# A change to a kernel

A Trainium2 kernel in raw Bass. Each change is traced through the code before it is run; then its result is given, and at the end why.

## The inputs

From the reference program:

~~~python
kernel_name = 'mk_gnn_ffn_d2_gnn_r32_93c08c'
~~~

The reference program's inputs, by name, type and shape:

~~~text
x: float32 [3125, 256]
src: int32 [50000]
dst: int32 [50000]
edge_attr_3: float32 [50000, 3]
L0_gnn_Wp1: float32 [256, 256]
L0_gnn_bp1: float32 [256]
L0_gnn_Wm1: float32 [256, 512]
L0_gnn_bm1: float32 [256]
L0_gnn_Wm2: float32 [256, 512]
L0_gnn_bm2: float32 [256]
L0_gnn_Wm3: float32 [256, 512]
L0_gnn_bm3: float32 [256]
L0_gnn_ln2_g: float32 [256]
L0_gnn_ln2_b: float32 [256]
L0_gnn_ln3_g: float32 [256]
L0_gnn_ln3_b: float32 [256]
L0_ffn_Wg: float32 [256, 8]
L0_ffn_bg: float32 [8]
L0_ffn_W1: float32 [8, 256, 1024]
L0_ffn_b1: float32 [8, 1024]
L0_ffn_W2: float32 [8, 1024, 256]
L0_ffn_b2: float32 [8, 256]
L1_gnn_W: float32 [256, 256]
L1_gnn_a_src: float32 [8, 32]
L1_gnn_a_dst: float32 [8, 32]
L1_gnn_edge_W: float32 [256, 3]
L1_gnn_edge_b: float32 [256]
L1_gnn_bias: float32 [256]
L1_ffn_gate_w: float32 [256, 16]
L1_ffn_gate_b: float32 [16]
L1_ffn_w1: float32 [16, 256, 512]
L1_ffn_w2: float32 [16, 256, 512]
L1_ffn_w3: float32 [16, 512, 256]
~~~

## The kernel

This version passes the check below. Parts that the changes do not touch are left out, as marked.

~~~python
from contextlib import ExitStack, contextmanager
import concourse.bass as bass
from concourse import mybir
ALU = mybir.AluOpType
ACT = mybir.ActivationFunctionType
AX = mybir.AxisListType
F32 = mybir.dt.float32
BF16 = mybir.dt.bfloat16
I32 = mybir.dt.int32
U32 = mybir.dt.uint32
P = 128
N = 3125
# ... lines 13 to 17 left out
D = 256
H = 8
HD = D // H
# ... lines 21 to 23 left out
TILES = 416
# ... lines 25 to 34 left out
    def __init__(self, eng, sem, at=0):
# ... lines 36 to 88 left out
    g.before = g.sb("before", [P, 1])
# ... lines 90 to 95 left out
def constants(g):
    nc = g.nc
    g.ident = g.sb("ident", [P, P])
# ... lines 99 to 104 left out
    g.ramp = g.sb("ramp", [P, P])
# ... lines 106 to 112 left out
    with nc.Block() as block:
        @block.gpsimd
        def _(pool):
            pool.memset(g.ident[:], 0.0).then_inc(zero_done, 1)
# ... lines 117 to 120 left out
            pool.affine_select(out=g.head_of[:, 0:D].rearrange("p (h d) -> p h d", h=H),
                               in_=g.head_of[:, 0:D].rearrange("p (h d) -> p h d", h=H), compare_op=ALU.not_equal, fill=1.0,
                               base=0, pattern=[[-1, H], [0, HD]], channel_multiplier=1)
            pool.affine_select(out=g.head_of[:, D:], in_=g.head_of[:, D:], compare_op=ALU.not_equal, fill=1.0,
                               base=0, pattern=[[-1, H]], channel_multiplier=1)
            pool.affine_select(out=g.ident[:], in_=g.ident[:], compare_op=ALU.not_equal, fill=1.0,
# ... lines 127 to 129 left out
            pool.iota(g.ramp[:], pattern=[[1, P]], base=0, channel_multiplier=0,
# ... lines 131 to 140 left out
        def _(dve):
            dve.wait_ge(tri_done, 2)
            dve.memset(g.onesb[:], 1.0)
            dve.tensor_copy(g.identb[:], g.ident[:])
            dve.tensor_copy(g.belowb[:], g.below[:])
            dve.wait_ge(ramp_done, 1)
            dve.tensor_scalar(g.node_base[:], g.ramp[:], float(NB), None, ALU.mult)
            dve.tensor_copy(g.rampb[:], g.ramp[:])
# ... lines 149 to 157 left out
class LayerWeights:
# ... lines 159 to 188 left out
        for at in range(0, self.PLANES, 32):
# ... lines 190 to 198 left out
    def turn_first(self, pe, ps, turned):
        for k in range(2):
            for o in range(2):
                end = pe.transpose(ps[:, k, o * P:(o + 1) * P], self.raw[self.FIRST][:, o, k * P:(k + 1) * P],
                                   self.g.ident[:])
# ... lines 204 to 209 left out
    def load_later(self, act):
# ... lines 211 to 213 left out
        for j, n in enumerate(("a_src", "a_dst")):
            for h in range(H):
                at = h * HD
                act.dma_start(self.by_head[at % P:at % P + HD, at // P, j * H + h:j * H + h + 1],
                              w["L1_gnn_" + n][h, :].unsqueeze(1), allow_slow_non_contiguous=True)\
                   .then_inc(self.vectors, 16)
        pairs = [(g.row[n][:], w[n].rearrange("(a n) -> a n", a=1)) for n in self.ROWS]
        pairs += [(g.wide[n][:], w[n].rearrange("(a n) -> a n", a=1).broadcast_to([P, D])) for n in self.SPREAD]
        for n, (matrix, bias) in self.gates.items():
            pairs += [(g.w[n][:], matrix.rearrange("(k p) e -> p k e", p=P)),
                      (g.wide[n][:], bias.rearrange("(a n) -> a n", a=1).broadcast_to([P, matrix.shape[1]]))]
        for j in range(9):
            pairs += [(g.encode_raw[3 * j:3 * j + 3, :], w["L1_gnn_edge_W"].rearrange("o f -> f o"))]
        pairs += [(g.encode_raw[27:30, :], w["L1_gnn_edge_b"].rearrange("(a n) -> a n", a=1).broadcast_to([3, D]))]
# ... lines 228 to 230 left out
    def copy_later(self, act):
        g = self.g
        for j, (n, k) in enumerate(self.blocks):
            act.wait_ge(self.turned, j + 1)
            out, turned = g.w[n][:, k, 0:D], self.ps[j % 2][:, 0:D]
            if n == "L1_gnn_W":
                out = g.w[n][:, k, 0:D + H].rearrange("p (h l) -> p h l", h=H)[:, :, 0:HD]
# ... lines 238 to 242 left out
        act.copy(g.w["L1_gnn_W"][:, :, HD:D + H:HD + 1], folded[:, :, 1, :]).then_inc(self.copied, 1)
    def turn_later(self, pe):
        pe.wait_ge(self.loaded, 16 * len(self.LATER))
        for j, (n, k) in enumerate(self.blocks):
            if j >= 2:
                pe.wait_ge(self.copied, j - 1)
            for o in range(2):
                end = pe.transpose(self.ps[j % 2][:, o * P:(o + 1) * P], self.raw[n][:, o, k * P:(k + 1) * P],
                                   self.g.ident[:])
# ... lines 252 to 260 left out
class EdgeCount:
# ... lines 262 to 282 left out
    def hot(self, dve, n):
# ... lines 284 to 287 left out
        dve.tensor_tensor(self.hot_a[:, h, :, :], self.part_b[:, cols].unsqueeze(2).broadcast_to([P, U, P]),
                          self.g.rampb[:].unsqueeze(1).broadcast_to([P, U, P]), ALU.is_equal).then_inc(self.hot_done, 1)
        dve.tensor_tensor(self.hot_b[:, h, :, :], self.col_b[:, cols].unsqueeze(2).broadcast_to([P, U, NB]),
                          self.g.rampb[:, 0:NB].unsqueeze(1).broadcast_to([P, U, NB]),
                          ALU.is_equal).then_inc(self.hot_done, 1)
# ... lines 293 to 312 left out
class NodeCount:
    U = 7
    HALVES = EC // U
    def __init__(self, g, ctx):
# ... lines 317 to 319 left out
        self.step, self.hot = sb("step", [P, 2, self.U, P], BF16), sb("hot", [P, 2, self.U, NB], BF16)
# ... lines 321 to 334 left out
    def steps(self, act, n):
# ... lines 336 to 340 left out
        for u in range(U):
            last = act.activation(self.step[:, n % 2, u, :], self.g.ramp[:], ACT.Sign,
                                  bias=self.part[:, U * n + u:U * n + u + 1], scale=1.0)
        last.then_inc(self.stepped, 1)
    def hots(self, dve, n):
# ... lines 346 to 350 left out
        dve.tensor_tensor(self.hot[:, n % 2, :, :], self.col_b[:, U * n:U * (n + 1)].unsqueeze(2).broadcast_to([P, U, NB]),
                          self.g.rampb[:, 0:NB].unsqueeze(1).broadcast_to([P, U, NB]),
                          ALU.is_equal).then_inc(self.hot_done, 1)
    def add_up(self, pe, ps):
        U, g = self.U, self.g
        for n in range(self.HALVES):
            pe.wait_ge(self.hot_done, n + 1)
            pe.wait_ge(self.stepped, n + 1)
            for u in range(U):
                end = pe.matmul(ps[:, 0:NB], self.step[:, n % 2, u, :], self.hot[:, n % 2, u, :],
# ... lines 361 to 382 left out
class Tiles:
    QUART = TILES // 4
    def __init__(self, g):
        self.g = g
        g.tile_src = g.sb("tile_src", [P, TILES], I32)
        g.tile_node = g.sb("tile_node", [P, TILES])
# ... lines 389 to 417 left out
    def windows_act(self, act):
# ... lines 419 to 424 left out
        act.dma_start(self.ends[0:self.QUART, :], self.upto[P - 1:P - 1 + P * (NB - 1):P].rearrange("(a n) -> a n", a=1)
                      .broadcast_to([self.QUART, NB - 1]), allow_slow_non_contiguous=True).then_inc(self.ends_loaded, 16)
# ... lines 427 to 431 left out
        act.dma_start(self.windows[1:EC, 5 * P:5 * P + 1], self.linear[0, P - 1:EPAD - 1:P].unsqueeze(1),
# ... lines 433 to 456 left out
    def windows_dve(self, dve):
# ... lines 458 to 460 left out
        ch.link(dve.scalar_tensor_tensor(out=self.ends[q, :], in0=self.ends[q, :], scalar=1.0, in1=g.ramp[q, 0:NB - 1],
                                         op0=ALU.add, op1=ALU.add))
        ch.link(dve.tensor_tensor(self.past[q], self.index[q, :].unsqueeze(2).broadcast_to([self.QUART, 4, NB - 1]),
                                  self.ends[q, :].unsqueeze(1).broadcast_to([self.QUART, 4, NB - 1]), ALU.is_ge))
# ... lines 465 to 467 left out
        ch.link(dve.tensor_scalar(self.node[:], g.ramp[:, 0:NB], g.first_node[:, 0:1], None, ALU.add))
# ... lines 469 to 489 left out
        self.goes_wide, self.row, self.end = sb("goes_wide", [P, 4, P]), sb("row", [P, 4]), sb("end", [P, 2, 4])
# ... lines 491 to 494 left out
    def tables_dve(self, dve):
        g, q, n = self.g, slice(0, self.QUART), self.QUART
        ch = self.ch = Chain(dve, self.chain)
        W = g.edge_window
        dst, before = W[q, :, 0:P], W[q, :, 5 * P]
        dve.wait_ge(self.q.sem, self.q.at(64))
        ch.link(dve.tensor_scalar(self.first_node[q], self.block[q], float(P), None, ALU.mult))
        ch.link(dve.tensor_tensor(self.local[q], dst, self.first_node[q].unsqueeze(2).broadcast_to([n, 4, P]), ALU.subtract))
# ... lines 503 to 512 left out
        ch.link(dve.tensor_tensor(self.comes[q], W[q, :, 0], before, ALU.is_equal))
        ch.mark(dve.tensor_tensor(self.comes[q], self.comes[q], self.within[q, :, 0], ALU.mult))
        ch.link(dve.tensor_tensor(self.one[q], self.local[q, :, 0], self.local[q, :, P - 1], ALU.is_equal))
# ... lines 516 to 522 left out
        dve.tensor_tensor(self.goes_wide[q], g.ones[q].unsqueeze(1).broadcast_to([n, 4, P]),
                          self.goes[q].unsqueeze(2).broadcast_to([n, 4, P]), ALU.mult).then_inc(self.goes_ready, 1)
# ... lines 525 to 533 left out
    def take_dve(self, dve):
# ... lines 535 to 540 left out
        dve.tensor_copy(by_tile(g.tile_node), turned()).then_inc(self.taken, 1)
        dve.wait_ge(self.turned, 3)
        dve.tensor_scalar(by_tile(g.goes_on), turned(), -1.0, BIG, ALU.add, ALU.mult).then_inc(self.taken, 1)
    def tables_pe(self, pe):
# ... lines 545 to 547 left out
        for k in range(4):
            end = pe.transpose(out(k), g.edge_window[0:n, k, P:2 * P], g.ident[0:n, 0:n])
        end.then_inc(self.turned, 1)
        pe.wait_ge(self.taken, 1)
        for k in range(4):
            end = pe.transpose(out(k), self.local[0:n, k, :], g.ident[0:n, 0:n])
# ... lines 554 to 556 left out
        for k in range(4):
            end = pe.matmul(out(k), self.goes_wide[0:n, k, :], g.ident[0:n, 0:n], start=True, stop=True)
# ... lines 559 to 570 left out
def prologue(g, src, dst, attr, x, w, weights_ctx, table):
# ... lines 572 to 586 left out
    with ExitStack() as ctx:
# ... lines 588 to 590 left out
        with ExitStack() as load_ctx:
# ... lines 592 to 598 left out
            with nc.Block() as block:
                @block.sync
                def _(sp):
                    sp.wait_ge(filled, 3)
                    load_rows(sp, dst_i, dst, 1, dst_loaded)
                    for a, b in ((0, 112), (112, P - 1)):
                        sp.dma_start(next_i[a:b, :], dst[(a + 1) * EC:b * EC + 1:EC].unsqueeze(1),
                                     allow_slow_non_contiguous=True).then_inc(dst_loaded, 16)
                        sp.dma_start(before_i[a + 1:b + 1, :], dst[(a + 1) * EC - 1:b * EC:EC].unsqueeze(1),
# ... lines 608 to 678 left out
def place_edges(g, ctx):
# ... lines 680 to 709 left out
    with nc.Block() as block:
        @block.tensor
        def _(pe):
            unsorted = pe.value_load(g.unsorted[0:1, 0:1], min_val=0, max_val=1)
            with pe.If(unsorted > 0):
                counting.add_up(pe, ps_count)
                pe.wait_ge(start_ready, 1)
                pe.matmul(ps_seen[:, 0:NB], g.ident[:], start[:], start=True, stop=True).then_inc(seen_ready, 1)
                def step(c, k, last=False):
                    hot, hot_col = hot_a[:, k, :], hot_b[:, k, :]
                    pe.wait_ge(turned_copied, c + 1)
                    pe.transpose(ps_hotT[:, k % 2, 0:P], hot, g.identb[:]).then_inc(turned, 1)
# ... lines 722 to 731 left out
                    pe.matmul(ps_seen[:, 0:NB], hot, hot_col, start=False, stop=True,
# ... lines 733 to 756 left out
        def _(dve):
            unsorted = dve.value_load(g.unsorted[0:1, 0:1], min_val=0, max_val=1)
            with dve.If(unsorted > 0):
                counting.split(dve)
                for n in range(counting.HALVES):
                    counting.hot(dve, n)
# ... lines 763 to 768 left out
                with dve.Fori(0, ROUNDS) as i:
                    dve.wait_ge(seen_ready, U * i + 1)
                    dve.tensor_tensor(hot_a[:], part_base[:, ds(U * i, U)].unsqueeze(2).broadcast_to([P, U, P]),
                                      g.node_base[:].unsqueeze(1).broadcast_to([P, U, P]), ALU.is_equal).then_inc(hot_ready, 1)
                    dve.tensor_tensor(hot_b[:], col[:, ds(U * i, U)].unsqueeze(2).broadcast_to([P, U, NB]),
                                      g.ramp[:, 0:NB].unsqueeze(1).broadcast_to([P, U, NB]), ALU.is_equal)\
# ... lines 775 to 815 left out
def first_layer(g, x_loaded, first_loaded, table):
# ... lines 817 to 828 left out
    with ExitStack() as ctx:
# ... lines 830 to 838 left out
        with nc.Block() as block:
            @block.vector
            def _(dve):
# ... lines 842 to 871 left out
                ch.mark(dve.tensor_tensor(keep[:, 1:EC], dst[:, 1:EC], dst[:, 0:EC - 1], ALU.is_equal))
                ch.link(dve.tensor_tensor(goes_on[:], dst[:, EC - 1:EC], g.before[:], ALU.is_equal))
                ch.mark(dve.tensor_scalar(g.keep_neg[:], keep[:], -1.0, BIG, ALU.add, ALU.mult))
                ch.mark(dve.tensor_scalar(goes_on_row[:], g.ones[:], goes_on[:, 0:1], None, ALU.mult))
                ch.mark(dve.tensor_scalar(in_first[:], dst, dst[:, 0:1], None, ALU.is_equal))
                ch.link(dve.tensor_tensor(g.carry_in_neg[:], dst[:, 0:1], g.before[:], ALU.is_equal))
# ... lines 878 to 909 left out
            def _(pe):
                pe.wait_ge(first_loaded, 64)
                weights.turn_first(pe, ps_w, weights_turned)
                def turn(b):
# ... lines 914 to 916 left out
                    for j in range(2):
                        end = pe.transpose(ps_t[:, b % BANKS, j * P:(j + 1) * P], g.cur[:, b, j * P:(j + 1) * P], g.ident[:])
# ... lines 919 to 935 left out
                pe.matmul(ps_w[:, 0, 0:P], goes_on_row[:], g.ident[:], start=True, stop=True).then_inc(cont_turned, 1)
# ... lines 937 to 1016 left out
def pool_layer(g, name, table, states, x, weights, bias, product, residual, out, next_table=None, moments=False, first=False, windows=False, tables=False):
# ... lines 1018 to 1043 left out
    with ExitStack() as ctx:
# ... lines 1045 to 1061 left out
        with nc.Block() as block:
# ... lines 1063 to 1191 left out
            def _(pe):
                def turn(b):
                    if b >= 2:
                        pe.wait_ge(x_copied, b - 1)
                    for j in range(2):
                        end = pe.transpose(ps_x[:, b % 2, j * P:(j + 1) * P], x[:, b, j * P:(j + 1) * P], g.ident[:])
# ... lines 1198 to 1218 left out
                for j in range(2):
                    end = pe.transpose(ps_t[:, j * P:(j + 1) * P], state[:, (EC - 1) % U, j * P:(j + 1) * P], g.ident[:])
                end.then_inc(turned, 1)
                pe.wait_ge(carried, 1)
                for j in range(2):
                    end = pe.transpose(ps_c[:, j * P:(j + 1) * P], runs[:, j, 0:P], g.ident[:])
                end.then_inc(turned, 1)
                def turn_best(b):
# ... lines 1227 to 1229 left out
                    for j in range(2):
                        end = pe.transpose(ps_x[:, b % BANKS, j * P:(j + 1) * P], best[:, b % R, j * P:(j + 1) * P], g.ident[:])
# ... lines 1232 to 1268 left out
def dense(g, name, x, weights, width, out, table=None, relu_bias=None, x_table=None):
# ... lines 1270 to 1274 left out
    with ExitStack() as ctx:
# ... lines 1276 to 1278 left out
        with nc.Block() as block:
            @block.tensor
            def _(pe):
                def turn(b):
                    if b >= BANKS:
                        pe.wait_ge(copied, b - BANKS + 1)
                    for j in range(2):
                        last = pe.transpose(ps_t[:, b % BANKS, j * P:(j + 1) * P], x[:, b, j * P:(j + 1) * P], g.ident[:])
# ... lines 1287 to 1334 left out
def attention(g, name, table, states, x, bias):
    nc = g.nc
    B, PAIRS, QUADS = 8, 4, 2
    BATCHES = TILES // B
    W, A, L = D + 2 * H, D + H, HD + 1
    QUART, SLOTS = TILES // 4, 3 * B
# ... lines 1341 to 1346 left out
    expanded, prod_done, reduced, scored, scores_turned = (sem("expanded"), sem("prod_done"), sem("reduced"), sem("scored"),
                                                           sem("scores_turned"))
    scan_chain, argued, raised, tops_cut, back_turned, parts_in = (sem("scan_chain"), sem("argued"), sem("raised"),
                                                                   sem("tops_cut"), sem("back_turned"), sem("parts_in"))
    weighed, hot_built, summed, evicted = sem("weighed"), sem("hot_built"), sem("summed"), sem("evicted")
    states_stored = [sem(f"states_stored{k}") for k in range(2)]
    to_dve, to_pe, to_act, to_pool, tail, used_rows = (sem("to_dve"), sem("to_pe"), sem("to_act"), sem("to_pool"),
                                                       sem("tail"), sem("used_rows"))
    ends_turned, joined, share_chain, argued_chain = sem("ends_turned"), sem("joined"), sem("share_chain"), sem("argued_chain")
    got = g.dma_counts[0:6]
    ends_got, firsts_got, firsts_stored = g.dma_counts[6], g.dma_counts[7], g.dma_counts[8]
    last_got = g.dma_counts[0:2 * R]
    quads = TILES // 4
    at_quad = lambda k: (got[k % 6], 64 * (k // 6 + 1))
    for k in range(6):
        got[k].made = 64 * len(range(k, quads, 6))
    ends_got.made, firsts_got.made, firsts_stored.made = 64, 64, 64
    states_v = states.rearrange("(t j) f -> j t f", j=P)
    slots = lambda first, n: slice(first % SLOTS, first % SLOTS + n)
    with ExitStack() as ctx:
        sb = lambda n, s, d=F32: g.sb(name + "_" + n, s, d, ctx)
        rows = sb("rows", [P, NB, A])
        at_src = sb("at_src", [P, SLOTS, W])
        spread = sb("spread", [P, 2, B * P])
        nodes = sb("nodes", [P, 2, B * P], BF16)
        stack = sb("stack", [30, 2, B * P], BF16)
        flags = sb("flags", [B * H, 2, 2, P + 1])
        score = sb("score", [P, 2, B, H])
        flat = lambda tile: tile[:].rearrange("p b f -> p (b f)")
        cur, new, spare = flat(g.cur), flat(g.new), g.edge_flat[:]
        state = cur[:, 0:2 * B * W].rearrange("p (s t f) -> p s t f", s=2, t=B)
        hot = cur[:, 2 * B * W:2 * B * W + 4 * 4 * P].rearrange("p (s t j) -> p s t j", s=4, t=4)
        part = new[:, 0:4 * PARTS * W].rearrange("p (s t f) -> p s t f", s=PARTS, t=4)
        prod = sb("prod", [P, 4, A])
        renc = spare[:, 0:4 * A].rearrange("p (s t f) -> p s t f", s=2, t=2)
        runs64 = spare[0:B * H, 4 * A:4 * A + P]
        arg64 = spare[0:B * H, 4 * A + P:4 * A + 2 * P]
        tops64 = spare[0:B * H, 4 * A + 2 * P:4 * A + 3 * P]
        back64 = spare[0:B * H, 4 * A + 3 * P:4 * A + 5 * P].rearrange("p (a e) -> p a e", a=2)
        by_head = lambda ap: ap.rearrange("p t (h l) -> p t h l", h=H)
        by_8 = at_src[0:H, B:SLOTS, :].rearrange("p t f -> p (t f)")
        top_8, top_runs = by_8[:, 0:TILES], by_8[:, TILES:2 * TILES + 1]
        args8 = by_8[:, 2 * TILES + 1:4 * TILES + 1].rearrange("p (a t) -> p a t", a=2)
        faded = by_8[:, 4 * TILES + 1:6 * TILES + 1].rearrange("p (a t) -> p a t", a=2)
        ends_t = cur[:, 0:3 * TILES].rearrange("p (j t) -> p j t", j=3)
        sum_runs = cur[:, 3 * TILES:6 * TILES + 3].rearrange("p (j t) -> p j t", j=3)
        carry = new[0:QUART, 0:4 * A].rearrange("p (c f) -> p c f", c=4)
        share = new[:, 4 * A:4 * A + R * D].rearrange("p (r f) -> p r f", r=R)
        small = new[:, 4 * A + R * D:4 * A + R * D + 8 * 4 * H]
        join = small[:, 0:4 * 4 * H].rearrange("p (z a c h) -> p z a c h", z=2, a=2, c=4)
        carry_top = small[:, 4 * 4 * H:5 * 4 * H].rearrange("p (c h) -> p c h", c=4)
        both_top = small[:, 5 * 4 * H:6 * 4 * H].rearrange("p (c h) -> p c h", c=4)
        per_head = small[:, 6 * 4 * H:6 * 4 * H + R * H].rearrange("p (r h) -> p r h", r=R)
        ps_e = g.ps(name + "_e", [P, 512], ctx=ctx)
# ... lines 1401 to 1406 stand in the diff
                table_v = table.rearrange("(q j) f -> j q f", j=P)
                for q in range(0, NB, R):
                    sp.dma_start(rows[:, q:q + R, :], table_v[:, q:q + R, 0:A]).then_inc(rows_loaded, 16)
                sp.wait_ge(ready, 3)
                def load(i):
                    k = i % 2
                    cols = slice(B * P * i, B * P * (i + 1))
                    if i >= 2:
                        sp.wait_ge(spread_built, i - 1)
                    sp.dma_start(nodes[:, k, :], g.tile_nodes[cols].rearrange("(a n) -> a n", a=1).broadcast_to([P, B * P]))\
                      .then_inc(nodes_in[k], 16)
                    if i >= 2:
                        sp.wait_ge(encoded, PAIRS * (i - 1))
                    for j in range(3):
                        sp.dma_start(stack[9 * j:9 * j + 9, k, :], g.tile_attr[:, cols]).then_inc(stack_in[k], 16)
                    if i >= 2:
                        sp.wait_ge(tops_cut, i - 1)
                    sp.dma_start(flags[:, k, :, 0:P], g.tile_flags[B * i:B * (i + 1)].rearrange("t h a e -> (t h) a e"))\
                      .then_inc(flags_in[k], 16)
                def store(i):
                    sp.wait_ge(evicted, B * (i + 1))
                    sp.dma_start(states_v[:, B * i:B * (i + 1), :], state[:, i % 2, :, :]).then_inc(states_stored[i % 2], 16)
                for i in range(BATCHES + 4):
                    if i < BATCHES:
                        load(i)
                    if i >= 4:
                        store(i - 4)
                for k in range(2):
                    sp.wait_ge(states_stored[k], 16 * len(range(k, BATCHES, 2)))
            @block.gpsimd
            def _(pool):
                for t in range(TILES):
                    if t >= SLOTS and t % 4 == 0:
                        pool.wait_ge(weighed, (t - SLOTS) // 4 + 1)
                    pool.indirect_dma_start(
                        out=at_src[:, t % SLOTS, :], out_offset=None, in_=table,
                        in_offset=bass.IndirectOffsetOnAxis(ap=g.tile_src[:, t:t + 1], axis=0))\
                        .then_inc(at_quad(t // 4)[0].sem, 16)
                pool.wait_ge(weighed, quads)
                for k in range(2):
                    pool.wait_ge(states_stored[k], 16 * len(range(k, BATCHES, 2)))
                for index, to, q in ((g.row_last, 0, ends_got), (g.row_first, 4, firsts_got)):
                    for k in range(4):
                        pool.indirect_dma_start(
                            out=at_src[0:QUART, to + k, :], out_offset=None, in_=states,
                            in_offset=bass.IndirectOffsetOnAxis(ap=index[0:QUART, k:k + 1], axis=0)).then_inc(q.sem, 16)
                pool.wait_ge(to_pool, 1)
                for k in range(4):
                    pool.indirect_dma_start(
                        out=states, in_=at_src[0:QUART, 4 + k, :], in_offset=None,
                        out_offset=bass.IndirectOffsetOnAxis(ap=g.row_first[0:QUART, k:k + 1], axis=0)).then_inc(firsts_stored.sem, 16)
                pool.wait_ge(firsts_stored.sem, firsts_stored.at(64))
                for b in range(NB):
                    i, k = b // R, b % R
                    if i >= 2 and k == 0:
                        pool.wait_ge(used_rows, i - 1)
                    pool.indirect_dma_start(
                        out=at_src[:, 8 + R * (i % 2) + k, :], out_offset=None, in_=states,
                        in_offset=bass.IndirectOffsetOnAxis(ap=g.sum_row[:, b:b + 1], axis=0))\
                        .then_inc(last_got[b % (2 * R)].sem, 16)
            @block.tensor
            def _(pe):
                def front(p, blocks):
                    i, j = p // PAIRS, p % PAIRS
                    if j == 0:
                        pe.wait_ge(stack_in[i % 2], 48 * (i // 2 + 1))
                        pe.wait_ge(spread_built, i + 1)
                    if p >= 1:
                        pe.wait_ge(enc_taken, p)
                    for t in range(2):
                        at = P * (2 * j + t)
                        end = pe.matmul(ps_e[:, t * D:(t + 1) * D], stack[:, i % 2, at:at + P], g.encode[:], start=True, stop=True)
                    end.then_inc(encoded, 1)
                    if p >= 2:
                        pe.wait_ge(prod_done, p - 1)
                    for t in range(2):
                        at = P * (2 * j + t)
                        end = pe.matmul(ps_h[:, 2 * (p % 2) + t, 0:A], spread[:, i % 2, at:at + P],
                                        rows[:, ds(blocks[2 * j + t], 1), :].rearrange("p a f -> p (a f)"), start=True, stop=True)
                    end.then_inc(expanded, 1)
                def turn_scores(i):
                    pe.wait_ge(scored, i + 1)
                    if i >= 1:
                        pe.wait_ge(parts_in, QUADS * i)
                    pe.transpose(ps_b[0:B * H, 0:P], score[:, i % 2, :, :].rearrange("p t h -> p (t h)"), g.ident[:])\
                      .then_inc(scores_turned, 1)
# ... lines 1493 to 1500 stand in the diff
                        pe.wait_ge(weighed, k + 1)
                        pe.wait_ge(hot_built, k + 1)
                    for t in range(4 * k + 2 * half, 4 * k + 2 * half + 2):
                        if t >= 2:
                            pe.wait_ge(evicted, t - 1)
                        pe.matmul(ps_sum[:, t % 2, 0:W], hot[:, k % 4, t % 4, :], part[:, k % PARTS, t % 4, :],
                                  start=True, stop=True).then_inc(summed, 1)
                pe.wait_ge(rows_loaded, 16 * (NB // R))
                for s in range(BATCHES + 3):
                    if s < BATCHES:
                        _, blocks = nc.values_load_multi_w_load_instructions(
                            g.tile_block[0:1, B * s:B * (s + 1)], engines=[mybir.EngineType.PE], min_val=0, max_val=NB - 1,
                            skip_runtime_bounds_check_because="a count of 24 comparisons")
                    if s < BATCHES:
                        front(PAIRS * s, blocks)
                        front(PAIRS * s + 1, blocks)
                    if 1 <= s <= BATCHES:
                        turn_scores(s - 1)
                    if s >= 3:
                        sums(QUADS * (s - 3), 0)
# ... lines 1521 to 1534 stand in the diff
                cut = [(0, P), (P, P), (2 * P, H)]
                for k in range(4):
                    end = pe.transpose(ps_b[0:H, n * k:n * (k + 1)], at_src[0:n, k, A:W], g.ident[0:n, 0:n])
                end.then_inc(to_dve, 1)
                for j, (at, m) in enumerate(cut):
                    for k in range(4):
                        end = pe.transpose(ps_h[0:m, j, n * k:n * (k + 1)], at_src[0:n, k, at:at + m], g.ident[0:n, 0:n])
                end.then_inc(ends_turned, 1)
                pe.wait_ge(to_pe, 2)
                pe.wait_ge(evicted, TILES)
                for a, place in ((0, (ps_sum[:, 0, :], ps_sum[:, 1, :], ps_e)), (1, (ps_h[:, 0, :], ps_h[:, 1, :], ps_h[:, 2, :]))):
                    for j, (at, m) in enumerate(cut):
                        end = pe.matmul(place[j][0:m, 0:TILES], g.head_of[:, at:at + m], faded[:, a, :], start=True, stop=True)
                    end.then_inc(to_dve, 1)
                pe.wait_ge(to_pe, 4)
                for k in range(4):
                    end = pe.transpose(ps_b[0:n, H * k:H * (k + 1)], top_runs[:, k:TILES:4], g.ident[0:H, 0:H])
                end.then_inc(to_dve, 1)
                for k in range(4):
                    for j, (at, m) in enumerate(cut):
                        end = pe.transpose(ps_h[0:n, k, at:at + m], sum_runs[0:m, j, k:TILES:4], g.ident[0:m, 0:m])
                end.then_inc(to_dve, 1)
            @block.scalar
            def _(act):
                act.preload_act_table(ACT.Exp)
                act.wait_ge(ready, 2)
                def positive(p):
                    act.wait_ge(encoded, p + 1)
                    if p >= 2:
                        act.wait_ge(prod_done, p - 1)
                    act.activation(by_head(renc[:, p % 2, :, :])[:, :, :, 0:HD],
                                   ps_e[:].rearrange("p (t h l) -> p t h l", t=2, h=H), ACT.Relu).then_inc(enc_taken, 1)
                def raise_scores(i):
                    act.wait_ge(argued, i + 1)
                    if i >= 1:
                        act.wait_ge(back_turned, i)
                    act.activation(back64[:, 0, :], arg64, ACT.Exp).then_inc(raised, 1)
                def send_parts(i):
                    act.wait_ge(back_turned, i + 1)
# ... lines 1574 to 1582 stand in the diff
                        i = t // B
                        if i >= 2 and t % B == 0:
                            act.wait_ge(states_stored[i % 2], 16 * (i // 2))
                        act.copy(state[:, i % 2, t % B, :], ps_sum[:, t % 2, 0:W]).then_inc(evicted, 1)
                for s in range(BATCHES + 3):
                    if s < BATCHES:
                        positive(PAIRS * s)
                        positive(PAIRS * s + 1)
                    if s >= 3:
                        evict(QUADS * (s - 3), 0)
                    if 1 <= s <= BATCHES:
                        raise_scores(s - 1)
                    if s >= 3:
                        evict(QUADS * (s - 3), 1)
                    if s < BATCHES:
                        positive(PAIRS * s + 2)
                    if s >= 3:
# ... lines 1600 to 1609 stand in the diff
                by_tile = lambda ap: ap.rearrange("p (c t) -> p t c", c=4)
                for j, m in ((0, P), (1, P), (2, H)):
                    act.copy(ends_t[0:m, j, :].rearrange("p (t c) -> p t c", c=4), by_tile(ps_h[0:m, j, 0:TILES])).then_inc(tail, 1)
                act.wait_ge(tail, 3)
                act.sem_inc(to_pe, 1)
                act.wait_ge(to_act, 1)
                act.activation(faded[:], args8[:], ACT.Exp).then_inc(to_pe, 1)
                act.wait_ge(to_act, 2)
                act.activation(join[0:QUART, 1, :, :, :], join[0:QUART, 0, :, :, :], ACT.Exp).then_inc(joined, 1)
            @block.vector
            def _(dve):
                dve.memset(renc[:].rearrange("p s t (h l) -> p (s t h) l", h=H)[:, :, HD:L], 1.0).then_inc(ready, 1)
                dve.memset(stack[:], 1.0).then_inc(ready, 1)
                dve.memset(flags[:, :, :, P:P + 1], -BIG).then_inc(ready, 1)
                dve.tensor_tensor(x[:], x[:], bias.unsqueeze(1).broadcast_to([P, NB, D]), ALU.add).then_inc(ready, 1)
                dve.wait_ge(ready, 4)
                def build_spread(i):
                    dve.wait_ge(nodes_in[i % 2], 16 * (i // 2 + 1))
                    if i >= 2:
                        dve.wait_ge(expanded, PAIRS * (i - 1))
                    dve.tensor_scalar(spread[:, i % 2, :], nodes[:, i % 2, :], g.part_index[:, 0:1], None, ALU.is_equal)\
                       .then_inc(spread_built, 1)
                def product(p):
                    dve.wait_ge(expanded, p + 1)
                    dve.wait_ge(enc_taken, p + 1)
                    j = 2 * (p % 2)
                    if j == 0 and p >= 2:
                        dve.wait_ge(reduced, p // 2)
                    dve.tensor_tensor(prod[:, j:j + 2, :], ps_h[:, j:j + 2, 0:A], renc[:, p % 2, :, :], ALU.mult).then_inc(prod_done, 1)
                def reduce_quad(k):
                    dve.wait_ge(prod_done, 2 * (k + 1))
                    dve.tensor_reduce(score[:, k // 2 % 2, 4 * (k % 2):4 * (k % 2) + 4, :],
                                      by_head(prod[:]), AX.X, ALU.add).then_inc(reduced, 1)
                def finish_scores(i):
                    dve.wait_ge(reduced, QUADS * (i + 1))
                    for k in range(QUADS * i, QUADS * (i + 1)):
                        q, upto = at_quad(k)
                        dve.wait_ge(q.sem, q.at(upto))
                    s = score[:, i % 2, :, :]
                    ch = Chain(dve, scan_chain, 2 * i)
                    if i >= 1:
                        ch.sync()
                    ch.mark(dve.tensor_tensor(s, s, at_src[:, slots(B * i, B), A:W], ALU.add))
                    dve.wait_ge(scan_chain, 2 * i + 1)
                    dve.scalar_tensor_tensor(out=s, in0=s, scalar=0.2, in1=s, op0=ALU.mult, op1=ALU.max).then_inc(scored, 1)
                def scan_up(i):
                    dve.wait_ge(scores_turned, i + 1)
                    dve.wait_ge(flags_in[i % 2], 16 * (i // 2 + 1))
                    dve.tensor_tensor_scan(runs64, flags[:, i % 2, 0, 0:P], ps_b[0:B * H, 0:P], 0.0, ALU.add, ALU.max)\
                       .then_inc(scan_chain, 1)
                def scan_down(i):
                    dve.wait_ge(scan_chain, 2 * i + 2)
                    dve.tensor_tensor_scan(tops64[:, ::-1], flags[:, i % 2, 0, P:0:-1], runs64[:, ::-1], 0.0, ALU.add, ALU.max)\
                       .then_inc(argued_chain, 1)
                def argue(i):
                    dve.wait_ge(argued_chain, i + 1)
                    if i >= 1:
                        dve.wait_ge(raised, i)
                    dve.tensor_tensor(arg64, ps_b[0:B * H, 0:P], tops64, ALU.subtract).then_inc(argued, 1)
                def cut_tops(i):
                    if i >= 1:
                        dve.wait_ge(back_turned, i)
                    dve.tensor_tensor(back64[:, 1, :], tops64, flags[:, i % 2, 1, 0:P], ALU.mult).then_inc(tops_cut, 1)
                def weigh(k):
                    dve.wait_ge(parts_in, k + 1)
# ... lines 1675 to 1686 stand in the diff
                    if last:
                        finish_scores(s - 1)
                    if new:
                        product(PAIRS * s)
                    if last:
                        scan_up(s - 1)
                        scan_down(s - 1)
                    if old:
                        build_hot(QUADS * (s - 2))
                    if last:
                        argue(s - 1)
                    if new:
                        product(PAIRS * s + 1)
                        reduce_quad(QUADS * s)
                    if last:
                        cut_tops(s - 1)
                    if s + 1 < BATCHES:
                        build_spread(s + 1)
                    if old:
                        weigh(QUADS * (s - 2))
                    if new:
                        product(PAIRS * s + 2)
                    if old:
                        build_hot(QUADS * (s - 2) + 1)
                        weigh(QUADS * (s - 2) + 1)
                    if new:
                        product(PAIRS * s + 3)
                        reduce_quad(QUADS * s + 1)
                n = QUART
                ch = Chain(dve, share_chain)
                by_tile = lambda ap: ap.rearrange("p (c t) -> p t c", c=4)
                in_tiles = lambda ap: ap.rearrange("p (t c) -> p t c", c=4)
                dve.wait_ge(to_dve, 1)
                dve.wait_ge(evicted, TILES)
                for k in range(2):
                    dve.wait_ge(states_stored[k], 16 * len(range(k, BATCHES, 2)))
                ch.mark(dve.memset(top_runs[:, 0:1], -BIG))
                ch.mark(dve.memset(sum_runs[:, :, 0:1], 0.0))
                ch.link(dve.tensor_copy(in_tiles(top_8), by_tile(ps_b[0:H, 0:TILES])))
                ch.link(dve.tensor_tensor_scan(top_runs[:, 1:TILES + 1], g.goes_on[0:H, :], top_8, -BIG, ALU.add, ALU.max))
                ch.mark(dve.tensor_tensor(args8[:, 0, :], top_8, top_runs[:, 1:TILES + 1], ALU.subtract))
                ch.link(dve.tensor_tensor(args8[:, 1, :], top_runs[:, 0:TILES], g.goes_on[0:H, :], ALU.add))
                ch.link(dve.tensor_tensor(args8[:, 1, :], args8[:, 1, :], top_runs[:, 1:TILES + 1], ALU.subtract))
                dve.sem_inc(to_act, 1)
                dve.wait_ge(to_dve, 2)
                dve.wait_ge(tail, 3)
                for j, (m, fade) in enumerate(((P, ps_sum[:, 0, :]), (P, ps_sum[:, 1, :]), (H, ps_e))):
                    ch.mark(dve.tensor_tensor(ends_t[0:m, j, :], ends_t[0:m, j, :], fade[0:m, 0:TILES], ALU.mult))
                ch.sync()
                dve.wait_ge(to_dve, 3)
                for j, m in enumerate((P, P, H)):
                    ch.mark(dve.tensor_tensor_scan(sum_runs[0:m, j, 1:TILES + 1], ps_h[0:m, j, 0:TILES], ends_t[0:m, j, :],
                                                   0.0, ALU.mult, ALU.add))
# ... lines 1740 to 1744 left out
                ch.link(dve.tensor_tensor(carry_top[0:n], ps_b[0:n, 0:4 * H].rearrange("p (c h) -> p c h", c=4),
                                          g.comes_in[0:n].unsqueeze(2).broadcast_to([n, 4, H]), ALU.add))
                ch.link(dve.tensor_tensor(both_top[0:n], carry_top[0:n], first[:, :, A:W], ALU.max))
                ch.mark(dve.tensor_tensor(join[0:n, 0, 0, :, :], first[:, :, A:W], both_top[0:n], ALU.subtract))
# ... lines 1749 to 1752 left out
                wide = lambda a: join[0:n, 1, a, :, :].unsqueeze(3).broadcast_to([n, 4, H, HD])
                heads = lambda ap: ap.rearrange("p c (h l) -> p c h l", h=H)
                ch.mark(dve.tensor_copy(first[:, :, A:W], both_top[0:n]))
                ch.mark(dve.tensor_tensor(heads(first[:, :, 0:D]), heads(first[:, :, 0:D]), wide(0), ALU.mult))
                ch.mark(dve.tensor_tensor(first[:, :, D:A], first[:, :, D:A], join[0:n, 1, 0, :, :], ALU.mult))
                ch.mark(dve.tensor_tensor(heads(carry[:, :, 0:D]), heads(ps_h[0:n, :, 0:D]), wide(1), ALU.mult))
                ch.link(dve.tensor_tensor(carry[:, :, D:A], ps_h[0:n, :, D:A], join[0:n, 1, 1, :, :], ALU.mult))
                ch.link(dve.tensor_tensor(first[:, :, 0:A], first[:, :, 0:A], carry[:], ALU.add))
# ... lines 1761 to 1763 left out
                for i in range(NB // R):
# ... lines 1765 to 1768 left out
                    ch.link(dve.tensor_scalar(per_head, row[:, i % 2, :, D:A], 1e-10, None, ALU.max))
                    ch.link(dve.reciprocal(per_head, per_head))
                    ch.link(dve.tensor_tensor(per_head, per_head, g.has_edge[:, cols].unsqueeze(2)
                                              .broadcast_to([P, R, H]), ALU.mult))
                    ch.link(dve.tensor_tensor(heads_of(share), heads_of(row[:, i % 2, :, 0:D]),
                                              per_head.unsqueeze(3).broadcast_to([P, R, H, HD]), ALU.mult))
# ... lines 1775 to 1787 left out
        self.nothing = None
# ... lines 1789 to 1792 left out
def route(g, m, logits, biases):
# ... lines 1794 to 1800 left out
    S = m.STREAMS
# ... lines 1802 to 1809 left out
    with ExitStack() as ctx:
        sb = lambda k, s, d=F32: g.sb(n + "_" + k, s, d, ctx)
        best, which = sb("best", [P, NB, 8]), sb("which", [P, NB, 8], U32)
        chosen, hot, upto = sb("chosen", [P, NB, 2]), sb("hot", [P, C, X]), sb("upto", [P, C, X])
# ... lines 1814 to 1829 left out
        with nc.Block() as block:
            @block.vector
            def _(dve):
                ch = Chain(dve, own)
                ch.mark(dve.tensor_scalar(no_node[:], g.part_index[:], N // NB - 0.5, -1000.0, ALU.is_gt, ALU.mult))
                ch.link(dve.tensor_tensor(logits[:], logits[:], g.wide[n][:].unsqueeze(1).broadcast_to([P, NB, X]), ALU.add))
# ... lines 1836 to 1844 left out
                ch.link(dve.tensor_tensor(hot[:], chosen[:].rearrange("p b j -> p (b j)").unsqueeze(2).broadcast_to([P, C, X]),
                                          g.ramp[:, 0:X].unsqueeze(1).broadcast_to([P, C, X]), ALU.is_equal))
                for e in range(X):
                    ch.mark(dve.tensor_tensor_scan(upto[:, :, e], g.ones[:, 0:C], hot[:, :, e], 0.0, ALU.mult, ALU.add))
# ... lines 1849 to 1864 left out
                ch.link(dve.tensor_tensor(upto[:], upto[:], base[:].unsqueeze(1).broadcast_to([P, C, X]), ALU.add))
                ch.link(dve.tensor_tensor(upto[:], upto[:], hot[:], ALU.mult))
# ... lines 1867 to 1872 left out
                ch.link(dve.tensor_tensor(hot_tile[:], tile_of[:].unsqueeze(2).broadcast_to([P, C, m.tiles]),
                                          order[:].unsqueeze(1).broadcast_to([P, C, m.tiles]), ALU.is_equal))
                ch.mark(dve.tensor_scalar(node_parts[:, :, 0, :], hot_tile[:], g.part_index[:, 0:1], None, ALU.mult))
                ch.mark(dve.tensor_tensor(node_parts[:, :, 1, :], hot_tile[:],
                                          g.ramp[:, 0:C].unsqueeze(2).broadcast_to([P, C, m.tiles]), ALU.mult))
                ch.mark(dve.tensor_copy(node_parts[:, :, 2, :], hot_tile[:]))
                ch.link(dve.tensor_tensor(hot_in[:], in_tile[:].unsqueeze(2).broadcast_to([P, C, P]),
                                          g.ramp[:].unsqueeze(1).broadcast_to([P, C, P]), ALU.is_equal))
                dve.sem_inc(placed_ready, 1)
                ch.link(dve.tensor_tensor(passed[:], order[:].unsqueeze(2).broadcast_to([P, m.tiles, X]),
                                          tiles_upto[:].unsqueeze(1).broadcast_to([P, m.tiles, X]), ALU.is_ge))
# ... lines 1884 to 1886 left out
                ch.link(dve.tensor_tensor(repeat[:, S:], tile_f[:, S:], tile_f[:, 0:m.tiles - S], ALU.is_equal))
# ... lines 1888 to 1892 left out
                ch.mark(dve.tensor_scalar(spare[:], g.ramp[:, 0:T], float(P), float(P * C), ALU.mult, ALU.add))
# ... lines 1894 to 1922 left out
            if biases:
                @block.sync
                def _(sp):
                    sp.dma_start(raw_b1[:], biases[0]).then_inc(biases_loaded, 16)
                    sp.dma_start(m.b2[:], biases[1].unsqueeze(0).broadcast_to([P, X, D])).then_inc(biases_loaded, 16)
                    sp.wait_ge(biases_loaded, 32)
            @block.tensor
            def _(pe):
                if biases:
                    pe.wait_ge(biases_loaded, 32)
                    for j in range(HC):
                        last = pe.transpose(ps_b1[:, j * X:(j + 1) * X], raw_b1[:, j * P:(j + 1) * P], g.ident[0:X, 0:X])
# ... lines 1935 to 1944 left out
def experts(g, m, weights_in, weights_out, x, final):
# ... lines 1946 to 1949 left out
    T, S = m.tiles, m.STREAMS
# ... lines 1951 to 1965 left out
    back = (g.cur, g.new)
    stored = g.out_counts
    with ExitStack() as ctx:
# ... lines 1969 to 1974 left out
        nothing = sb("nothing", [1, S, NI + 1])
# ... lines 1976 to 1978 left out
        with nc.Block() as block:
# ... lines 1980 to 2022 left out
            def _(pe):
# ... lines 2024 to 2027 left out
                def turn(i, k):
# ... lines 2029 to 2032 left out
                    for j in range(2):
                        last = pe.transpose(ps_t[:, s, j * P:(j + 1) * P], row[:, s, j * P:(j + 1) * P], g.ident[:])
# ... lines 2035 to 2075 left out
            def _(act):
# ... lines 2077 to 2108 left out
                for i in range(NB // R):
                    cols = slice(R * i, R * (i + 1))
                    for j in range(2):
                        for a, b in ((0, wide), (wide, top)):
                            act.dma_start(back[j][a:b, cols, :], rows_v[a:b, j, cols, :]).then_inc(back_loaded[i], 16)
            @block.vector
            def _(dve):
# ... lines 2116 to 2147 left out
                for t in range(NB + 4):
                    for b, j, added in ((t, 0, first), (t - 1, 1, second)):
# ... lines 2150 to 2155 left out
                        dve.scalar_tensor_tensor(out=x[0:top, b, :], in0=back[j][0:top, b, :],
# ... lines 2157 to 2188 left out
        m.nothing = weights_out[0, 0:1, 0:1]
# ... lines 2190 to 2193 left out
def write_program(nc, A, out):
    with ExitStack() as ctx:
# ... lines 2196 to 2200 left out
        with ExitStack() as weights_ctx:
            prologue(g, A["src"], A["dst"], A["edge_attr_3"], A["x"], A, weights_ctx, table)
# ... lines 2203 to 2209 left out
        mixture(g, mix0, g.x, (A["L0_ffn_b1"], A["L0_ffn_b2"]),
                [A["L0_ffn_W1"]], A["L0_ffn_W2"])
        W = D + 2 * H
# ... lines 2213 to 2218 left out
        mixture(g, mix1, g.x, None, [A["L1_ffn_w1"], A["L1_ffn_w2"]], A["L1_ffn_w3"], out)
# ... lines 2220 to 2234 left out
~~~

## The check

Each version is built for the chip and then run in the instruction-level simulator with its race detector on. The run must end, and the outputs must be finite and agree with the reference within bounds. A version can fail by a data race, a semaphore race, a deadlock, NaN or inf, wrong values, a read of memory that it has not written, or a refusal by the build. The simulator fills memory that was never written with NaN and refuses most reads of bytes that still belong to an earlier tile.

## Change 1, to the kernel above

~~~diff
--- before.py
+++ after.py
@@ -1401,6 +1401,7 @@
         ps_h = g.ps(name + "_h", [P, 4, 512], ctx=ctx)
         ps_sum = g.ps(name + "_sum", [P, 2, 512], ctx=ctx)
         ps_b = g.ps(name + "_b", [P, 512], ctx=ctx)
+        back = ps_b[:, P:2 * P].rearrange("p (a t h) -> p a t h", a=2, t=B)
         with nc.Block() as block:
             @block.sync
             def _(sp):
@@ -1493,8 +1494,11 @@
                 def turn_back(i):
                     pe.wait_ge(raised, i + 1)
                     pe.wait_ge(tops_cut, i + 1)
+                    if i >= 1:
+                        pe.wait_ge(weighed, QUADS * i)
                     for a in range(2):
-                        end = pe.transpose(ps_b[:, P + B * H * a:P + B * H * (a + 1)], back64[:, a, :], g.ident[0:B * H, 0:B * H])
+                        at = P + B * H * a
+                        end = pe.transpose(ps_b[:, at:at + B * H], back64[:, a, :], g.ident[0:B * H, 0:B * H])
                     end.then_inc(back_turned, 1)
                 def sums(k, half):
                     if half == 0:
@@ -1521,14 +1525,14 @@
                         sums(QUADS * (s - 3), 1)
                     if s < BATCHES:
                         front(PAIRS * s + 2, blocks)
-                    if 1 <= s <= BATCHES:
-                        turn_back(s - 1)
                     if s >= 3:
                         sums(QUADS * (s - 3) + 1, 0)
                     if s < BATCHES:
                         front(PAIRS * s + 3, blocks)
                     if s >= 3:
                         sums(QUADS * (s - 3) + 1, 1)
+                    if 1 <= s <= BATCHES:
+                        turn_back(s - 1)
                 pe.wait_ge(ends_got.sem, ends_got.at(64))
                 pe.wait_ge(parts_in, QUADS * BATCHES)
                 n = QUART
@@ -1574,9 +1578,8 @@
                     for k in range(QUADS * i, QUADS * (i + 1)):
                         if k >= PARTS:
                             act.wait_ge(summed, 4 * (k - PARTS + 1))
-                        both = ps_b[:, P:2 * P].rearrange("p (a t h) -> p a t h", a=2, t=B)
                         act.copy(part[:, k % PARTS, :, D:W].rearrange("p t (a h) -> p a t h", a=2),
-                                 both[:, :, 4 * (k % 2):4 * (k % 2) + 4, :]).then_inc(parts_in, 1)
+                                 back[:, :, 4 * (k % 2):4 * (k % 2) + 4, :]).then_inc(parts_in, 1)
                 def evict(k, half):
                     for t in range(4 * k + 2 * half, 4 * k + 2 * half + 2):
                         act.wait_ge(summed, t + 1)
@@ -1600,10 +1603,10 @@
                         evict(QUADS * (s - 3) + 1, 0)
                     if s < BATCHES:
                         positive(PAIRS * s + 3)
+                    if s >= 3:
+                        evict(QUADS * (s - 3) + 1, 1)
                     if 1 <= s <= BATCHES:
                         send_parts(s - 1)
-                    if s >= 3:
-                        evict(QUADS * (s - 3) + 1, 1)
                 act.wait_ge(ends_turned, 1)
                 for k in range(2):
                     act.wait_ge(states_stored[k], 16 * len(range(k, BATCHES, 2)))
@@ -1675,12 +1678,15 @@
                     p = part[:, k % PARTS, :, :]
                     dve.tensor_tensor(p[:, :, 0:D].rearrange("p t (h l) -> p t h l", h=H),
                                       by_head(at_src[:, slots(4 * k, 4), 0:A])[:, :, :, 0:HD],
-                                      p[:, :, D:A].unsqueeze(3).broadcast_to([P, 4, H, HD]), ALU.mult).then_inc(weighed, 1)
+                                      back[:, 0, 4 * (k % 2):4 * (k % 2) + 4, :].unsqueeze(3)
+                                      .broadcast_to([P, 4, H, HD]), ALU.mult).then_inc(weighed, 1)
                 def build_hot(k):
                     if k >= 4:
                         dve.wait_ge(summed, 4 * (k - 3))
-                    dve.tensor_tensor(hot[:, k % 4, :, :], g.tile_node[:, 4 * k:4 * k + 4].unsqueeze(2).broadcast_to([P, 4, P]),
-                                      g.ramp[:].unsqueeze(1).broadcast_to([P, 4, P]), ALU.is_equal).then_inc(hot_built, 1)
+                    dve.scalar_tensor_tensor(out=hot[:, k % 4, :, :], in0=g.ramp[:].unsqueeze(1).broadcast_to([P, 4, P]),
+                                             scalar=0.0,
+                                             in1=g.tile_node[:, 4 * k:4 * k + 4].unsqueeze(2).broadcast_to([P, 4, P]),
+                                             op0=ALU.add, op1=ALU.is_equal).then_inc(hot_built, 1)
                 build_spread(0)
                 for s in range(BATCHES + 2):
                     new, last, old = s < BATCHES, 1 <= s <= BATCHES, s >= 2
~~~

### Trace

1. Hunks in order.
 - `back` names `ps_b[:, P:2 * P]` as [128, 2, 8, 8].
 - `turn_back(i)` gains `pe.wait_ge(weighed, QUADS * i)`; its output columns are unchanged.
 - PE: `turn_back(s - 1)` moves to the end of step s, after `sums(..., 1)`.
 - ACT: `send_parts` reads `back`, which covers the same bytes as `both`.
 - ACT: `evict(QUADS*(s-3)+1, 1)` now precedes `send_parts(s - 1)`.
 - DVE: `weigh(k)` takes its multiplier from PSUM `back[:, 0, 4*(k%2):..., :]` instead of `p[:, :, D:A]`.
 - DVE: `build_hot` becomes a `scalar_tensor_tensor` with swapped inputs.

2. Names and values. Here B*H = 64, so the transposes fill columns 128..191 (a=0) and 192..255 (a=1), on 128 partitions. Viewed as (a t h), `back[:, 0, t, h]` is column 128+8t+h. `send_parts` put exactly those values in `part[..., D:D+8]`, which is `D:A` since A = D+8. For k odd, tiles 4..7 are taken on both sides. The multiplier is the same. No printed line of `attention` uses another `back`.

3. Operand legality. `weigh` has in0 `at_src` in SBUF, in1 fp32 in PSUM, and its output in SBUF. The Trainium skill's PSUM page allows at most one PSUM tensor input to VectorE, and there is one. Shapes are [128,4,8,32] on all sides. In `build_hot`, (ramp + 0.0) == tile_node gives the same 0/1 as before. Both inputs start at partition 0, the output is fp32, and the shapes are [128,4,128].

4. Does `turn_back(i)` overwrite values that `weigh` still needs? It writes batch i over batch i-1, whose weighs are k = 2i-2 and 2i-1. The new wait asks for `weighed` >= 2i. For i=1 that is 2, after weigh(1); for i=51 it is 102, after weigh(101). Batch 0 has no predecessor. The overwrite is ordered.

5. Can that wait lock? At s=2, `turn_back(1)` needs weigh(0) and weigh(1), both in DVE step 2. They need `parts_in` 1 and 2, which `send_parts(0)` gives at the end of ACT step 1, after `turn_back(0)` at the end of PE step 1. In DVE step 2, product(10) needs `expanded` 11, from front(10), which PE issues before `turn_back(1)`. `cut_tops(1)` needs `back_turned` 1, available. `build_hot(1)` has no wait.
 At a middle step s=20: `build_hot(37)` needs `summed` 136, that is, quads to 33, issued by PE step 19. weigh(37) needs `parts_in` 38, from `send_parts(18)` in ACT step 19. `turn_back(19)` needs `weighed` 38. No cycle.
 At s=52, `turn_back(51)` needs 102, the last weigh of DVE step 52, which needs `parts_in` 102 from ACT step 51.

6. Moved `evict` and `sums`. `sums(2(s-3)+1, 1)` waits for `evicted` t-1, supplied by the earlier half; the last `evict` waits only for those sums, now issued before `turn_back`. `send_parts(i)` waits for `summed` 4*(k-PARTS+1). The line setting PARTS is left out. With 4, k=2i+1 asks for 8i-8, the total issued through PE step i+1, and the preceding `evict` has already asked for that count. Larger values ask for less. SP's `load(s+1)` follows `store(s-4)`, which needs `evicted` 8(s-3), reached in ACT step s-1. This closes with no lock.

7. PE writes against the new DVE reads in the `ps_b` bank. `turn_scores(i+1)` writes columns 0..127 of the same bank. DVE step i+2 runs `finish_scores(i+1)`, then `scan_up(i+1)` with `dve.wait_ge(scores_turned, i + 2)`, and only later weigh(2i). So the write is over before the read. The weighs of batch i-1 were complete before `turn_back(i)`. Nor are the `back` values lost: a fresh transpose start clears bits over the bank, not data, and its columns are 0..127.

8. PE tail. The transposes into `ps_b[0:H, ...]` follow `pe.wait_ge(ends_got.sem, ends_got.at(64))`. Those gathers follow `pool.wait_ge(weighed, quads)`, with quads = 104. All weighs are done, so this closes.

9. ACT reads against the new DVE reads in the bank. The Trainium skill's PSUM page says ScalarE and VectorE on one bank and quadrant collide, reads against reads included, even at different bytes. `send_parts(i)` issues two copies, k=2i and 2i+1. weigh(2i) waits only for `parts_in` 2i+1, which the first copy gives. Does anything else order the second copy before it? For i <= 50, `scan_up(i+1)` precedes weigh(2i) and needs `turn_scores(i+1)`, which waits `parts_in` 2(i+1). This includes the second copy, so those batches close.

10. Last batch, i=51. weigh(102) is in DVE step s=53, where `last = 1 <= s <= BATCHES` is false with BATCHES = 52. No `scan_up` runs, and there is no `turn_scores(52)`. DVE does `build_hot(102)` (waits `summed` 396), then weigh(102) on `parts_in` 103. That is copy 102 alone. Copy 103 follows it on ACT at once, since its `summed` count of 400 (PARTS = 4) was met by the preceding `evict`. It reads `ps_b` columns 160..191 and 224..255 on all 128 partitions, while weigh(102) reads columns 128..159 of the same bank. No semaphore orders these two. In the old code weigh read SBUF `part`, so the one-count wait was enough. weigh(103) waits for 104 and is ordered.

11. Can timing hide it? `turn_back(51)` is released by weigh(101), after which DVE has only `build_hot(102)`, 512 fp32 elements, roughly 0.7 us. The transposes and two 64-element copies take a comparable time, so overlap is plausible and not excluded.

12. Weighing. Values, buffers, operand rules and progress all close. The one open place is the bank meeting of ACT's copy for k=103 with DVE's weigh(102), both reads, unordered by any printed line. It is a true bank collision on the chip if the two reads overlap; the uncertainty is whether the detector reports a pair of reads. The forecast is a data race of the PSUM bank kind at the last batch, with a pass as the near alternative.

Verdict before the run: it fails with a data race (chance of passing: 45 in 100).

### Result

The version failed with a data race.

~~~text
PsumBankConflict: PSUM bank conflict (core 0): DVE READ(ps_att_b) and the earlier Activation READ(ps_att_b) both use PSUM bank 7, partitions 0-31, and nothing orders them: the earlier instruction is Activation instruction #2205 and engine DVE is only synchronized with Activation instructions through #2204.
Prior Instruction I-26273 : ACT TensorCopy wait:S[att_summed]>=396 out=[dt.float32@sb_new_set+3520:[[6400, 128], [8, 2], [272, 4], [1, 8]]] in=[dt.float32@ps_att_b_set+160:[[512, 128], [64, 2], [1, 32]]]  update:S[att_parts_in]++1
Current Instruction I-28704 : DVE TensorTensor wait:S[att_parts_in]>=103 out=[dt.float32@sb_new_set+2176:[[6400, 128], [272, 4], [1, 256]]] in=[dt.float32@sb_att_at_src_set:[[6528, 128], [272, 4], [33, 8], [1, 32]], dt.float32@ps_att_b_set+128:[[512, 128], [1, 32], [0, 32]]] op=AluOpType.mult  update:S[att_weighed]++1
~~~

## Trying a fix

Step 10 found this: ACT #2205 (offset 160, `summed` 396) is copy 103, DVE I-28704 (offset 128, `parts_in` 103) is weigh(102); DVE is synchronized only through #2204, copy 102. Count 396 makes PARTS 5, not 4. `weigh` must await its whole batch's copies.

~~~diff
--- before.py
+++ after.py
@@ -1675,5 +1675,5 @@
                     dve.tensor_tensor(back64[:, 1, :], tops64, flags[:, i % 2, 1, 0:P], ALU.mult).then_inc(tops_cut, 1)
                 def weigh(k):
-                    dve.wait_ge(parts_in, k + 1)
+                    dve.wait_ge(parts_in, QUADS * (k // QUADS + 1))
                     p = part[:, k % PARTS, :, :]
                     dve.tensor_tensor(p[:, :, 0:D].rearrange("p t (h l) -> p t h l", h=H),
~~~

weigh(102) now waits for `parts_in` 104, so both ACT copies are over before DVE reads the bank; every earlier batch gets the same order. Copy 2i+1 depends only on sums of quads up to 2i-4, whose weighs precede weigh(2i), so no cycle appears. The later tail transposes still follow all weighs and copies. The remaining risk is a fault in the tail that the stop hid. Chance of passing: 90 in 100.

The patched version passed the check.

The pass confirms that waiting for both copies cures the fault; the patched version was not run on a chip. The wait adds a new order only between copy 103 and weigh(102), since `scan_up` already orders batches 0 to 50. The forecast's "depends only on sums of quads up to 2i-4" is false: the copy also follows `act.wait_ge(back_turned, i + 1)` and an `evict` that waits for quad 2i-3. Neither closes a cycle.

## Why change 1 failed

By the Trainium skill's PSUM page, two engines on one bank and quadrant collide, reads against reads included; a chip would raise `PSUM_COLLISION` and mostly return wrong data if the reads overlap. Before the change, `weigh` took its multiplier from SBUF `part`, so it did not touch the bank, and a wait for the one copy that it needed was enough.

The trace in hindsight. Steps 9 and 10 decided it, by separating the batches that a following `scan_up` orders from the last batch, which has none.

Step 10 is false in "its `summed` count of 400 (PARTS = 4)": the count is 396, and PARTS is 5. The conclusion stands, since the preceding `evict` already waits for 400. Step 6 used 4 conditionally; with 5 the count asked for is 8i-12, which is looser.

The doubt in step 12, whether the detector reports two reads, is settled: it does. The passing run also agrees with the closings of steps 4 to 8 on deadlock and values in the simulator.

To carry over. When an operand moves from SBUF to a PSUM bank that another engine also reads or writes, check that some chain of waits orders the new access against each of that engine's accesses to the same bank and quadrant, not only against the one that gives the data. Check the last trip separately, where ordering borrowed from the next batch disappears.
